# A change to a kernel

A Trainium2 kernel in raw Bass. Each change is traced through the code before it is run; then its result is given, and at the end why.

## The inputs

From the reference program:

~~~python
kernel_name = 'mk_gps_d1_gnn_r32_a1e355'
~~~

The reference program's inputs, by name, type and shape:

~~~text
x: float32 [3125, 256]
src: int32 [50000]
dst: int32 [50000]
edge_weight: float32 [50000]
L0_gnn_W: float32 [512, 256]
L0_gnn_b: float32 [256]
L0_mix_w_qkv: float32 [768, 256, 5]
L0_mix_bn_gamma: float32 [768]
L0_mix_bn_beta: float32 [768]
L0_mix_w_dw: float32 [768, 1, 5]
L0_mix_w_pw: float32 [768, 32, 1]
L0_mix_w_res: float32 [256, 512, 1]
L0_mix_b_res: float32 [256]
L0_ffn_Wr: float32 [256, 8]
L0_ffn_br: float32 [8]
L0_ffn_ln_g: float32 [8, 256]
L0_ffn_ln_b: float32 [8, 256]
L0_ffn_W1: float32 [8, 256, 1024]
L0_ffn_b1: float32 [8, 1024]
L0_ffn_W2: float32 [8, 1024, 256]
L0_ffn_b2: float32 [8, 256]
~~~

## The kernel

This version passes the check below. Parts that the changes do not touch are left out, as marked.

~~~python
from contextlib import ExitStack
import numpy as np
import concourse.bass as bass
from concourse import mybir
ALU = mybir.AluOpType
ACT = mybir.ActivationFunctionType
AX = mybir.AxisListType.X
F32 = mybir.dt.float32
BF16 = mybir.dt.bfloat16
F16 = mybir.dt.float16
I32 = mybir.dt.int32
I16 = mybir.dt.int16
ds = bass.ds
N, C, E = 3125, 256, 50000
T = 125
NT = N // T
EC = E // T
KC = 20
NK = EC // KC
GE = 32
NQ = GE
NF = 5
CODE = 0x3000
EG = 8
BG = 128 // GE
KG = (KC * T + 2 * NT * (GE - 1)) // GE
assert NK * KC == EC and KG <= 128
GM = (EC * T + NT * (GE - 1)) // GE
# ... lines 29 to 34 stand in the diff
RL = 3
BQ = 100
assert SB <= 2 * BQ and EU <= UP and UP % 12 == 0
SPARE = 2 * BQ * EG
MID = float(KG * GE // 2)
Q3 = 768
OC = Q3 // 128
NG = 16
TC = 500
NE, H = 8, 1024
TB = (2 * N + NE * 127) // 128
ZG = NE + 2
ZW = C + ZG
LA = [0, 3, 6, 9, 12, 13]
LN_ = 3
WIDE = 6
ROUND = 12582912.0
CEIL = 127.0 / 128 - 0.5 + 1.0 / 256
FLOOR = -0.5 + 1.0 / 256
SR = 8
YB = 5
AHEAD = 10
EARLY = 3
G0 = OC * 7
G1 = G0 + 9
GT = EU - 182
GH = 6
# ... lines 62 to 68 stand in the diff
    return (n - 1.0) / n - 0.5 + 0.5 / n
def down(n):
    return -0.5 + 0.5 / n
LN_EPS = 1e-5
MAXNORM = float(np.float32(1.0 - 1e-5))
REACH = float(np.arctanh(np.float64(MAXNORM)))
MIN_NORM = 1e-15
ATT_EPS = 1e-15
GR = 2 * RS
def need(eng, sem, count):
    if isinstance(count, int) and count <= 0:
        return
    eng.wait_ge(sem, count)
def over(eng, count, ring, body, ahead=0, peel=1):
    last = (count - ahead) // ring
    for t in range(min(peel * ring, count)):
        body(t, t % ring, t // ring)
    if last > peel:
        with eng.Fori(peel, last) as i:
            for s in range(ring):
                body(i * ring + s, s, i)
    for t in range(max(peel, last) * ring, count):
        body(t, t % ring, t // ring)
def tiles_to(k):
    return AHEAD + min((NT - AHEAD) * k // (NK - 1), NT - AHEAD)
def mark(seg):
    return G1 + (EU - GT - G1) * seg // SEG
def build(nc, io):
    with ExitStack() as ctx:
        def sb(name, shape, dt=F32):
            return ctx.enter_context(nc.sbuf_tensor(name, shape, dt))
        def sem(name):
            return ctx.enter_context(nc.semaphore(name))
        A = sb("arena_a", [128, OC * N])
        CC = sb("arena_c", [128, NT * C + 2 * N + GR * C])
        D = sb("arena_d", [128, 4 * H])
        ED = sb("arena_e", [128, 4 * H])
        X = sb("x", [128, NT, C])
# ... lines 107 to 114 left out
            def cut(n, dt=F32):
                a = area[:, at[0]:at[0] + n]
                at[0] += n
                return a if dt == F32 else a.bitcast(dt)
            return cut
        HC = A[:, :].rearrange("p (j n) -> p j n", j=OC)
        W1 = A[:, 0:NE * 2 * H].rearrange("p (e k h) -> p e k h", e=NE, k=2)
        b2s = A[:, NE * 2 * H:NE * 2 * H + NE * C].rearrange("p (e c) -> p e c", e=NE)
        ACC = CC[0:T, 2 * N:2 * N + NT * C].rearrange("p (t c) -> p t c", t=NT)
        S = CC[:, 0:2 * N]
        HT = S.rearrange("p (k n) -> p k n", k=2)
        R = CC[:, NT * C + 2 * N:]
        ring = R.rearrange("p (g c) -> p g c", g=GR)
        W2 = CC[:, 0:NE * 8 * C].rearrange("p (e k c) -> p e k c", e=NE, k=8)
        cut = cutter(small)
        iota, ident, ones = [cut(128) for _ in range(3)]
        pcol = cut(1)
        pcol2 = cut(1)
# ... lines 133 to 143 left out
         root) = [cut(NT)[0:T, :] for _ in range(18)]
        stats = cut(NT * 6)[0:T, :].rearrange("p (t k) -> p t k", t=NT)
        mean_, var_ = [cut(NT)[0:T, :] for _ in range(2)]
        prod = A[0:T, 0:NT * EC // 2].bitcast(F16).rearrange("p (t c k) -> p t c k", t=NT, c=KC)
        cut = cutter(A[:, NT * EC // 2:])
        same = cut((KC - 1) * EC // 2, BF16)[0:T, :].rearrange("p (s n) -> p s n", s=KC - 1)
        tile_c = cut(EC // 2, BF16)[0:T, :]
        pc = cut(EC)[0:T, :]
        e_q = cut(EC // 2, BF16)[0:T, :]
        member = A[0:T, NT * EC:NT * EC + NT * EC // 2].bitcast(BF16).rearrange("p (t c k) -> p t c k", t=NT, c=KC)
        cut = cutter(A)
        hotq = [cut(NQ * KC // 2, BF16)[0:T, :].rearrange("p (a q c) -> p a q c", q=NQ, c=2) for _ in range(2)]
        hotf = [cut(NF * NQ * KC // 2, BF16)[0:T, :].rearrange("p (a n c) -> p a n c", n=NF * NQ, c=2) for _ in range(2)]
        cut = cutter(A[:, 15000:])
        src_i, dst_i = [cut(EC, I32)[0:T, :] for _ in range(2)]
        w_e, src_f, tile_f, e1 = [cut(EC)[0:T, :] for _ in range(4)]
        zero = S[:, 3750:3750 + SPARE // BQ * GE * NF // 2]
        cut = cutter(A[:, 15000:])
        hotp = [cut(64 * KC, BF16)[0:T, :].rearrange("p (a n c) -> p a n c", n=128, c=4) for _ in range(2)]
        hb = [cut(C)[0:T, :] for _ in range(2)]
        ybuf = [cut(C)[0:T, :] for _ in range(2)] + [R[0:T, 2700 + C * s:2700 + C * s + C] for s in range(YB - 2)]
        cut = cutter(ED)
        field = cut(NF * EC // 2, BF16)[0:T, :].rearrange("p (f c) -> p f c", f=NF)
        iota_c = cut(128 * 4 // 2, BF16)[0:T, :].rearrange("p (n c) -> p n c", c=4)
        staged = cut(NK * GE * NF // 2)
        ebase = staged[0:T, 0:NT * NK // 2].bitcast(F16)
        stage = staged.bitcast(BF16).rearrange("p (k n) -> p k n", k=NK)
        didx = cut(NK, I32)
        keep_on = cut((NK - 1) * NT // 2 + 1, BF16)[:, 0:(NK - 1) * NT].rearrange("p (k t) -> p k t", t=NT)
        carry = [cut(GE * NF // 2, BF16)[0:NT, :] for _ in range(2)]
        gfirst_t = cut(NK)[0:NT, :]
        cut = cutter(ED[:, 3700:])
        trow, srow, nrow, orow = [cut(n, I32) for n in (UP // 4, UP // 3, UP // 3, NT)]
        cut = cutter(A[:, 5000:])
        kg = cut(2 * NT).rearrange("p (k t) -> p k t", k=2)
        rdiag = cut(2 * NT)[0:NT, :].rearrange("p (k t) -> p k t", k=2)
        rcol = cut(2)[0:NT, :]
        rlow = cut(NT)[0:NT, :]
# ... lines 182 to 188 stand in the diff
        iota_u, ubase, usb = [cut(UP) for _ in range(3)]
        ustep, ufrac, uneed = [cut(UP // 2, BF16)[0:NT, :] for _ in range(3)]
        usel = cut(UP, BF16).rearrange("p (q u) -> p q u", q=2)
        udiag = cut(4 * NT)[0:NT, :].rearrange("p (k t) -> p k t", k=4)
        ucol = cut(4)[0:NT, :]
        utile, uneed_f, upack = [cut(UP)[0:1, :] for _ in range(3)]
        place_hot = A[0:NT, 10000:10000 + NK * 64].bitcast(BF16).rearrange("p (k n) -> p k n", k=NK)
        cut = cutter(ED)
        recs_raw = cut(4 * 128 * NF // 2, BF16)[0:BQ, :].rearrange("p (q e f) -> p q e f", q=2, f=NF)
        wcols = cut(2 * UP)
        gix = cut(4 * BQ, I32)
        rowb = cut(UP, BF16)
        cut = cutter(ED)
        hot = [cut(T * 4, BF16).rearrange("p (n c) -> p n c", c=8) for _ in range(2)]
        cut = cutter(ED[:, 2656:])
        sel = [cut(T) for _ in range(SR)]
        cut = cutter(R)
        cut(2 * EC)
        gcmp = cut(NK * NT).rearrange("p (k t) -> p k t", k=NK)
        in_tile, in_chunk = [cut(NT * NK) for _ in range(2)]
        assert 2 * EC + 3 * NK * NT <= 2700
        cut = cutter(R[:, GR * C - 256:])
        ident_b, tri_b, ones_b = [cut(64, BF16) for _ in range(3)]
        ident_h = cut(64, F16)
        cut = cutter(R)
        pa, pb = [cut(EC)[0:T, :] for _ in range(2)]
        e_p = bn[0:T, 40:40 + EC // 2].bitcast(BF16)
        cut = cutter(D)
        ng, gcum, gcum2, gfirst, koff, delta = [cut(NT * NK) for _ in range(6)]
        tot_b = cut(NT * NK // 2, BF16)[0:T, :]
        dest, over_, spare, keep = [cut(NK) for _ in range(4)]
        dumped = cut(NK)
        ranked = cut(3 * NT).rearrange("p (k t) -> p k t", k=3)
        nblk, order = ranked[:, 0, :], ranked[:, 2, :]
        bcum = cut(NT)
        u4 = cut(4 * NT).rearrange("p (k t) -> p k t", k=4)
        ucum = cut(NT)
        cut = cutter(D)
# ... lines 227 to 231 left out
        cut = cutter(D)
        oT = [cut(500).rearrange("p (k n) -> p k n", k=4) for _ in range(2)]
        osq = cut(512)[0:T, :]
        cut = cutter(bn)
# ... lines 236 to 238 left out
        cut = cutter(S)
# ... lines 240 to 244 left out
        cut = cutter(D)
        zT = [cut(2 * T).rearrange("p (k n) -> p k n", k=2) for _ in range(2)]
        cut = cutter(D)
# ... lines 248 to 253 left out
        cut = cutter(D)
# ... lines 255 to 257 left out
        cut = cutter(node)
        xeT = [cut(2 * 128).rearrange("p (k n) -> p k n", k=2) for _ in range(2)]
        ysb = [cut(C) for _ in range(2)]
        cut = cutter(ED)
# ... lines 262 to 273 left out
        cut = cutter(bn)
# ... lines 275 to 281 left out
        ps = ctx.enter_context(nc.psum_tensor("ps", [128, 8, 512], F32))
# ... lines 283 to 291 left out
        dve_step, pool_step = sem("dve_step"), sem("pool_step")
# ... lines 293 to 296 left out
        mixed = sem("mixed")
# ... lines 298 to 308 left out
        landed, freed = sem("superblocks_landed"), sem("superblocks_free")
# ... lines 310 to 321 left out
        hot_ready, selm, g_mm, g_acc = sem("selection_hot"), sem("selection_ready"), sem("g_mm"), sem("g_acc")
# ... lines 323 to 330 left out
        w1_in, w2_in, b_in = sem("w1_in"), sem("w2_in"), sem("b_in")
# ... lines 332 to 340 left out
        def _(sp):
# ... lines 342 to 353 left out
            sp.dma_start(br[0:T, :], io["br"].partition_broadcast(T)).then_inc(ld_w, 16)
            sp.dma_start(b1T, io["b1T"]).then_inc(ld_w, 16)
            sp.dma_start(lng, io["ln_gT"].rearrange("(k p) e -> p k e", p=128)).then_inc(ld_w, 16)
            sp.dma_start(lnb, io["ln_bT"].rearrange("(k p) e -> p k e", p=128)).then_inc(ld_w, 16)
            y_t = io["y_d"].rearrange("(t p) c -> p t c", p=T)
            for t in range(NT):
                sp.wait_ge(y_ready, t + 1)
                sp.dma_start(y_t[:, t, :], ybuf[t % YB]).then_inc(y_out[t % YB], 16)
                if t == AHEAD + 4:
                    sp.wait_ge(u_steps, 1)
                    sp.wait_ge(e_dest, 1)
                    sp.dma_start(wq, io["w_qT"].rearrange("(k p) c -> p k c", p=128)).then_inc(ld_w, 16)
                    sp.dma_start(dw, io["w_dw"]).then_inc(ld_w, 16)
                    sp.dma_start(gamma, io["bn_gamma"]).then_inc(ld_w, 16)
                    sp.dma_start(beta, io["bn_beta"]).then_inc(ld_w, 16)
                    sp.dma_start(wres, io["w_resT"].rearrange("(k p) c -> p k c", p=128)).then_inc(ld_w, 16)
                    sp.dma_start(bres, io["b_res"].partition_broadcast(T)).then_inc(ld_w, 16)
            sp.wait_ge(e_scat, 16 * NK)
            sp.dma_start(recs_raw.rearrange("p q e f -> p q (e f)")[:, 0, :],
                         io["rec_d"][0:SPARE, :].rearrange("(q p g) n -> p q (g n)", q=2, p=BQ)[:, 0, :]).then_inc(recs_in, 16)
            sp.wait_ge(bd_zeroed, 1)
            for a in range(4):
                sp.dma_start(bd[32 * a:32 * a + 32, :, 32 * a:32 * a + 32],
                             io["w_pwT"].rearrange("k (j a c) -> k j a c", j=OC, a=4)[:, :, a, :]).then_inc(ld_bd, 16)
            def load_w2(e):
                sp.dma_start(W2[:, e, :, :], io["W2"][e]).then_inc(w2_in, 16)
            sp.wait_ge(u_rows, 1)
            left = {}
            for s in range(SB):
                d = s - (RS - RL)
                if d >= 0:
                    if d % 3 == 0:
                        packed = sp.value_load(nrow[0:1, d // 3:d // 3 + 1], min_val=0, max_val=2 ** 24 - 1)
                        for i in range(3):
                            left[d + i] = (packed >> 8 * i) & 255
                    sp.wait_ge(g_mm, sp.compute_val(left.pop(d) + 1))
                    sp.sem_inc(freed, 1)
                for b in range(2 * s, min(2 * s + 2, EB)):
# ... lines 392 to 399 stand in the diff
                t = 5 * u
# ... lines 401 to 411 stand in the diff
                load_w2(e)
            sp.dma_start(b2s, io["b2"].partition_broadcast(128)).then_inc(b_in, 16)
            out_t = io["out"][0:N, :].rearrange("(t p) c -> p t c", p=T)
            for u in range(5):
                t = 5 * u
                sp.dma_start(out_t[0:112, t:t + 5, :], X[0:112, t:t + 5, :]).then_inc(base_out, 16)
                sp.dma_start(out_t[112:T, t:t + 5, :], X[112:T, t:t + 5, :]).then_inc(base_out, 16)
        @block.gpsimd
        def _(pool):
            P = nc.gpsimd
            count = [0]
            def chain(ins):
                count[0] += 1
                ins.then_inc(pool_step, 1)
                pool.wait_ge(pool_step, count[0])
            P.iota(iota, [[1, 128]], base=0, channel_multiplier=0, allow_small_or_imprecise_dtypes=True).then_inc(pool_c, 1)
            P.iota(pcol, [[0, 1]], base=0, channel_multiplier=1, allow_small_or_imprecise_dtypes=True).then_inc(pool_c, 1)
            for mask, n in ((in_tile, NK), (in_chunk, NT)):
                m3 = mask.rearrange("p (a b) -> p a b", b=n)
                P.memset(m3[:, :, 0:1], 0.0).then_inc(pool_c, 1)
                P.memset(m3[:, :, 1:n], 1.0).then_inc(pool_c, 1)
            pool.wait_ge(ld_edges, 32)
            chain(P.tensor_copy(field[:, 2, :], w_e))
            chain(P.tensor_tensor(w_e, w_e, field[:, 2, :], ALU.subtract))
            chain(P.tensor_copy(field[:, 3, :], w_e))
            P.tensor_tensor(field[:, 4, :], w_e, field[:, 3, :], ALU.subtract).then_inc(e_field, 1)
            P.iota(pcol2, [[0, 1]], base=BQ, channel_multiplier=1, allow_small_or_imprecise_dtypes=True).then_inc(pool_c, 1)
            P.iota(spare, [[128, NK]], base=SPARE, channel_multiplier=1,
                   allow_small_or_imprecise_dtypes=True).then_inc(pool_c, 1)
            P.iota(iota_c, [[1, 128], [0, 4]], base=0, channel_multiplier=0, allow_small_or_imprecise_dtypes=True).then_inc(pool_c, 1)
            P.iota(iota_g, [[1, T], [0, 8]], base=0, channel_multiplier=0, allow_small_or_imprecise_dtypes=True).then_inc(pool_c, 1)
            P.memset(zero, 0.0).then_inc(zeroed, 1)
            pool.wait_ge(zeroed, 1)
            empty = zero.bitcast(I16).rearrange("p (b g e f) -> p b (g e) f", g=BG, e=GE, f=NF)
            for b in range(SPARE // BQ // BG):
                P.iota(empty[:, b, :, 0], [[1, 128]], base=CODE + 512 * b, channel_multiplier=0, allow_small_or_imprecise_dtypes=True).then_inc(zeroed, 1)
            kt = "p (k t) -> p k t"
            gfirst_k, gcum_k, koff_k, delta_k = [a.rearrange(kt, k=NK) for a in (gfirst, gcum, koff, delta)]
# ... lines 450 to 455 left out
            chain(P.tensor_tensor(spare, spare, places, ALU.subtract))
# ... lines 457 to 462 left out
            chain(P.tensor_tensor(delta_k, nblk.unsqueeze(1).to_broadcast([128, NK, NT]), step_k, ALU.subtract))
            P.tensor_copy(koff_k[:, :, 0:1], delta_k[:, :, 0:1])
            chain(P.tensor_tensor(koff_k[:, :, 1:NT], delta_k[:, :, 1:NT], delta_k[:, :, 0:NT - 1], ALU.subtract))
            chain(P.tensor_tensor(gcmp, gcmp, koff_k, ALU.mult))
            pool.sem_inc(e_offs, 1)
            P.iota(iota_u, [[1, UP]], base=0, channel_multiplier=0, allow_small_or_imprecise_dtypes=True).then_inc(pool_c, 1)
            for k in range(1, NK):
                P.tensor_scalar(place_hot[:, k, :], iota[0:NT, :], gfirst_t[:, k:k + 1], None, ALU.is_equal).then_inc(e_place, 1)
# ... lines 471 to 514 left out
        def _(pe):
# ... lines 516 to 581 left out
            nc.tensor.matmul(ps[:, 3, 0:UP], ones_b[0:NT, :], ustep, start=True, stop=True)
            nc.tensor.matmul(ps[:, 3, UP:2 * UP], ones_b[0:NT, :], ufrac, start=True, stop=True)
            nc.tensor.matmul(ps[:, 4, 0:UP], ones_b[0:NT, :], uneed, start=True, stop=True).then_inc(u_mm, 1)
# ... lines 585 to 595 left out
            for f in range(1, NF):
                for j in range(2):
                    for q in range(2):
                        mm = nc.tensor.matmul(ps[:, (1, 2, 5, 6)[f - 1], UP * j:UP * j + UP], recs_raw[:, q, 128 * j:128 * j + 128, f],
                                              usel[0:BQ, q, :], start=(q == 0), stop=(q == 1))
# ... lines 601 to 603 left out
            def sum_edges(u):
# ... lines 605 to 611 left out
                pe.wait_ge(landed, pe.compute_val(s + 1))
# ... lines 613 to 617 left out
                mm.then_inc(g_mm, 1)
# ... lines 619 to 692 left out
            for u in range(EU - GT, EU):
                sum_edges(u)
                if u == FIN:
# ... lines 696 to 704 left out
            for r in range(finished(EU - 5), NT):
                if r >= finished(EU - 3):
# ... lines 707 to 721 left out
            pe.wait_ge(w1_in, 16 * NE)
# ... lines 723 to 760 left out
        def _(act):
# ... lines 762 to 817 left out
            def select(b):
# ... lines 819 to 821 left out
                need(act, g_mm, (b - SR) // 2 + 1)
# ... lines 823 to 888 left out
                    sums_out(s)
                for b in range(2 * cut4[2], 2 * cut4[3]):
                    select(b + AH)
                if 2 <= s < NT + 2:
                    mix_copy(s - 2)
                for b in range(2 * cut4[3], 2 * cut4[4]):
                    select(b + AH)
                if s >= 3:
                    mix_store(s - 3)
            act.wait_ge(a_sq, NT)
            nc.scalar.activation(tmpa, o2, ACT.Sqrt).then_inc(row_out, 1)
            for t in range(NT):
                if t % 4 == 3:
                    for b in range(2 * (EU - GT + t // 4), 2 * (EU - GT + t // 4) + 2):
                        select(b + AH)
                act.wait_ge(ft_ready, t + 1)
                if t % 8 == 3:
                    act.dma_start(W2[:, t // 8, :, :], io["W2"][t // 8]).then_inc(w2_in, 16)
                need(act, f2_ready, t - 1)
                nc.scalar.activation(junk[t % 2].rearrange("p (q c) -> p q c", q=4), HC[0:T, 0:4, T * t:T * t + C // 4], ACT.Square,
                                     accum_out=f2[:, t:t + 1]).then_inc(f2_ready, 1)
            act.wait_ge(f2_ready, NT)
            nc.scalar.activation(tmpa, f2, ACT.Sqrt).then_inc(row_out, 1)
            act.wait_ge(row_in, 5)
            nc.scalar.activation(tmpb, tmpa, ACT.Tanh).then_inc(row_out, 1)
            def put_back(r):
                t = nc.s_assert_within(act.value_load(orow[0:1, r:r + 1], min_val=0, max_val=NT - 1), 0, NT - 1,
                                       skip_runtime_bounds_check_because="an order of the tiles")
                act.wait_ge(n_f, r + 1)
                nc.scalar.activation(X[0:T, ds(t, 1), :].rearrange("p a c -> p (a c)"), done_rows[r % 2], ACT.Copy).then_inc(n_x, 1)
            def turned(r):
                act.wait_ge(z_tr, r + 1)
                need(act, z_lg, r - 1)
                nc.scalar.activation(zT[r % 2], ps[:, r % 2, 0:256].rearrange("p (k n) -> p k n", k=2)[:, :, 0:T], ACT.Copy).then_inc(z_T, 1)
            for u in range(EU - GT + GH, EU):
                for b in range(2 * u, 2 * u + 2):
                    select(b + AH)
                for r in range(finished(u - 4), finished(u - 3)):
# ... lines 927 to 936 stand in the diff
                turned(r)
                if r >= finished(EU - 3):
                    put_back(r)
            act.wait_ge(row_in, 7)
            nc.scalar.activation(tmpb, tmpa, ACT.Sqrt).then_inc(row_out, 1)
            act.wait_ge(row_in, 8)
            nc.scalar.activation(e21, e21, ACT.Exp).then_inc(row_out, 1)
            for g in range(len(LA) - 1):
                n = LA[g + 1] - LA[g]
                act.wait_ge(l_hot, g + 1)
                nc.scalar.activation(owner[g % 2][:, 0:n, 1, :, :], owner[g % 2][:, 0:n, 0, :, :], ACT.Copy, scale=pone[0:T, :]).then_inc(l_own, 1)
            def gelu(b, s, r):
                need(act, m_g1, b + 1)
                need(act, m_gb, 3 * (b + 1))
                need(act, m_g2, b - 1)
                for j in range(8):
                    ins = nc.scalar.activation(gel[s % 2][:, 128 * j:128 * j + 128],
                                               psf[:, 1024 * (s % 2) + 128 * j:1024 * (s % 2) + 128 * j + 128], ACT.Gelu,
                                               bias=b1c[s % 2][:, j:j + 1])
                ins.then_inc(m_ge, 1)
                if not isinstance(b, int) or b >= 1:
                    y_copy(b - 1, (s + 3) % 4)
            def y_copy(b, s):
                need(act, m_g2, b + 1)
                need(act, m_wc, b + 1)
                need(act, added, 16 * (b - 1))
                nc.scalar.activation(ysb[s % 2], ps[:, 4 + s % 2, 0:C], ACT.Copy, scale=wcol[:, s:s + 1]).then_inc(m_y, 1)
            over(act, TB, 4, gelu)
            y_copy(TB - 1, (TB - 1) % 4)
        @block.vector
        def _(v):
            V = nc.vector
            count = [0]
            def chain(ins):
                count[0] += 1
                ins.then_inc(dve_step, 1)
                v.wait_ge(dve_step, count[0])
            V.memset(ones, 1.0)
# ... lines 975 to 979 left out
            V.tensor_scalar(ident_b, iota, pcol, None, ALU.is_equal)
            V.tensor_scalar(ident_h, iota, pcol, None, ALU.is_equal)
            V.tensor_scalar(ident, iota, pcol, None, ALU.is_equal)
# ... lines 983 to 987 left out
            for t in range(NT):
                hit = V.tensor_scalar(member[:, t, :, :].rearrange("p c k -> p (c k)"), tile_c, float(t), None, ALU.is_equal)
            hit.then_inc(e_mem, 1)
            V.memset(same[:, 0, 0:NK], 0.0)
            for d in range(1, KC):
                pair_ = V.tensor_tensor(same[:, d - 1, NK * d:EC], tile_c[:, NK * d:EC], tile_c[:, 0:EC - NK * d], ALU.is_equal)
            pair_.then_inc(e_pairs, 1)
            V.tensor_scalar(field[:, 1, :].bitcast(I16), src_i, float(CODE), None, ALU.add).then_inc(e_field, 1)
            v.wait_ge(ld_edges, 32)
            V.tensor_scalar(field[:, 0, :].bitcast(I16), dst_i, float(CODE), None, ALU.add).then_inc(e_field, 1)
# ... lines 998 to 1002 left out
            def layer_aggr():
                chain(V.tensor_tensor(tmpa, stats[:, :, 2], stats[:, :, 5], ALU.add))
                V.tensor_tensor(mean_, stats[:, :, 1], stats[:, :, 4], ALU.add)
                chain(V.tensor_tensor(tmpb, stats[:, :, 1], stats[:, :, 4], ALU.subtract))
# ... lines 1007 to 1019 left out
            V.scalar_tensor_tensor(tmpa, tmpa, float(C), rstd, ALU.mult, ALU.mult).then_inc(row_in, 1)
# ... lines 1021 to 1023 left out
            chain(V.tensor_tensor(delta, gcum2, ps[:, 2, 0:NT * NK], ALU.subtract))
# ... lines 1025 to 1039 left out
            chain(V.tensor_tensor(sq_s, sq_s, s1, ALU.subtract))
# ... lines 1041 to 1047 left out
            V.tensor_scalar(ng, gcum2, 1.0 / GE, up(GE), ALU.mult, ALU.add)
            chain(V.tensor_scalar(below, before_, 1.0 / GE, down(GE), ALU.mult, ALU.add))
            V.tensor_scalar(ng, ng, ROUND, -ROUND, ALU.add, ALU.add)
            chain(V.tensor_scalar(below, below, ROUND, -ROUND, ALU.add, ALU.add))
            chain(V.tensor_tensor(koff.rearrange("p (k t) -> p t k", k=NK), ng.rearrange(tk, t=NT), below.rearrange(tk, t=NT), ALU.subtract))
            chain(V.tensor_tensor_scan(gcum, in_chunk, koff, 0.0, ALU.mult, ALU.add))
            chain(V.tensor_tensor(gfirst, gcum, koff, ALU.subtract))
            chain(V.tensor_tensor(gcum2.rearrange(tk, t=NT), gfirst.rearrange("p (k t) -> p t k", k=NK), below.rearrange(tk, t=NT), ALU.subtract))
            chain(V.scalar_tensor_tensor(koff[0:T, :], gcum2[0:T, :], float(GE), before_[0:T, :], ALU.mult, ALU.add))
            chain(V.scalar_tensor_tensor(ebase, ps[0:T, 1, 0:NT * NK], -MID, koff[0:T, :], ALU.add, ALU.add))
            v.sem_inc(e_groups, 1)
            for u in range(5):
                V.tensor_tensor(prod[:, 5 * u:5 * u + 5, :, :], member[:, 5 * u:5 * u + 5, :, :],
                                ebase.rearrange(tk, t=NT)[:, 5 * u:5 * u + 5, :].unsqueeze(2).to_broadcast([T, 5, KC, NK]),
                                ALU.mult).then_inc(e_prod, 1)
            ng_t, below_t = ng.rearrange(tk, t=NT), below.rearrange(tk, t=NT)
            V.tensor_copy(kg[:, 1, :], ng_t[:, :, NK - 1])
            chain(V.scalar_tensor_tensor(kg[:, 0, :], ng_t[:, :, NK - 1], 32.0, iota[:, 0:NT], ALU.mult, ALU.add))
            keys, columns_ = kg[0:NT, 0, :], iota[0:NT, 0:NT]
            chain(V.tensor_tensor(rdiag, kg[0:NT, :, :], ident[0:NT, 0:NT].unsqueeze(1).to_broadcast([NT, 2, NT]), ALU.mult))
            chain(V.tensor_reduce(rcol, rdiag, AX, ALU.add))
            V.tensor_scalar(rrow[:, 0, :], keys, rcol[:, 0:1], rcol[:, 1:2], ALU.is_gt, ALU.mult)
            chain(V.tensor_scalar(rlow, keys, rcol[:, 0:1], None, ALU.is_lt))
            chain(V.tensor_reduce(rankc, rlow, AX, ALU.add))
            V.tensor_scalar(rrow[:, 1, :], columns_, rankc, rcol[:, 1:2], ALU.is_equal, ALU.mult)
            V.tensor_scalar(rrow[:, 2, :], columns_, rankc, pcol[0:NT, :], ALU.is_equal, ALU.mult).then_inc(e_rank, 1)
            chain(V.tensor_tensor(ng_t[:, :, 0:NK - 1], ng_t[:, :, 0:NK - 1], below_t[:, :, 1:NK], ALU.subtract))
            last_k = below[:, 0:(NK - 1) * NT].rearrange("p (k t) -> p k t", t=NT)
            chain(V.tensor_tensor(last_k, gcum_k[:, 0:NK - 1, :], ng.rearrange("p (t k) -> p k t", t=NT)[:, 0:NK - 1, :], ALU.mult))
            chain(V.tensor_scalar(keep_on, last_k, -1.0, pcol, ALU.add, ALU.is_equal))
            V.tensor_reduce(dumped[:, 0:NK - 1], keep_on, AX, ALU.add)
            own = in_chunk[0:NT, :].rearrange("p (k t) -> p k t", k=NK)
            chain(V.tensor_tensor(own, gfirst_k[0:NT, :, :], ident[0:NT, 0:NT].unsqueeze(1).to_broadcast([NT, NK, NT]), ALU.mult))
            chain(V.tensor_reduce(gfirst_t, own, AX, ALU.add))
            v.sem_inc(e_part, 1)
            def slots(lo, hi):
                cols = slice(KC * lo, KC * hi)
                chain(V.tensor_scalar(pa.rearrange("p (k c) -> p k c", k=NK)[:, lo:hi, :],
                                      ps[0:T, 3, 0:EC].rearrange("p (c k) -> p k c", c=KC)[:, lo:hi, :], MID, None, ALU.add))
                chain(V.tensor_scalar(pb[:, cols], pa[:, cols], 1.0 / GE, down(GE), ALU.mult, ALU.add))
                chain(V.tensor_scalar(e_p[:, cols], pb[:, cols], ROUND, -ROUND, ALU.add, ALU.add))
                chain(V.scalar_tensor_tensor(e_q[:, cols], e_p[:, cols], -float(GE), pa[:, cols], ALU.mult, ALU.add))
            def unit_steps():
                first, odd, whole, step = [u4[:, i, :] for i in range(4)]
                V.tensor_copy(orow[0:1, :], order[0:1, :])
# ... lines 1093 to 1105 stand in the diff
                V.tensor_scalar(ustep, iota_u[0:NT, :], ucol[:, 0:1], ucol[:, 3:4], ALU.is_ge, ALU.mult)
                V.tensor_scalar(ufrac, iota_u[0:NT, :], ucol[:, 0:1], ucol[:, 1:2], ALU.is_ge, ALU.mult)
                chain(V.tensor_scalar(uneed, iota_u[0:NT, :], ucol[:, 2:3], ucol[:, 1:2], ALU.is_ge, ALU.mult))
                v.sem_inc(u_steps, 1)
# ... lines 1110 to 1121 stand in the diff
                    chain(V.scalar_tensor_tensor(pk, a[:, :, 2], 256.0, a[:, :, 1], ALU.mult, ALU.add))
                    chain(V.scalar_tensor_tensor(out[0:1, :], pk, 256.0, a[:, :, 0], ALU.mult, ALU.add))
                by4 = utile.rearrange("p (a d) -> p a d", d=4)
                pk = upack[:, 0:UP // 4]
                chain(V.scalar_tensor_tensor(pk, by4[:, :, 3], 32.0, by4[:, :, 2], ALU.mult, ALU.add))
                chain(V.scalar_tensor_tensor(pk, pk, 32.0, by4[:, :, 1], ALU.mult, ALU.add))
                chain(V.scalar_tensor_tensor(trow[0:1, :], pk, 32.0, by4[:, :, 0], ALU.mult, ALU.add))
                v.sem_inc(u_rows, 1)
            v.wait_ge(e_slot, 1)
            v.wait_ge(e_field, 3)
            v.wait_ge(pool_c, 10)
            slots(0, 2)
            v.wait_ge(e_ranked, 1)
            chain(V.tensor_copy(ranked.rearrange("p k t -> p (k t)"), ps[:, 1, 0:3 * NT]))
            v.sem_inc(e_small, 1)
            for k in range(NK):
                cols = slice(KC * k, KC * k + KC)
                h = k % 2
                need(v, e_mm, k - 1)
                V.tensor_tensor(hotp[h], e_p[:, cols].rearrange("p (a c) -> p a c", c=4).unsqueeze(2).to_broadcast([T, KC // 4, 128, 4]),
                                iota_c.unsqueeze(1).to_broadcast([T, KC // 4, 128, 4]), ALU.is_equal)
                two = [T, KC // 2, NQ, 2]
                chain(V.tensor_tensor(hotq[h], e_q[:, cols].rearrange("p (a c) -> p a c", c=2).unsqueeze(2).to_broadcast(two),
                                      iota_c[:, 0:NQ, 0:2].unsqueeze(1).to_broadcast(two), ALU.is_equal))
                for f in range(NF):
                    last = V.tensor_tensor(hotf[h][:, :, NQ * f:NQ * f + NQ, :], hotq[h],
                                           field[:, f, cols].rearrange("p (a c) -> p a c", c=2).unsqueeze(2).to_broadcast(two), ALU.mult)
                last.then_inc(e_hot, 1)
                if k == 1:
                    slots(2, NK)
                    v.sem_inc(e_read, 1)
                    v.wait_ge(e_offs, 1)
                    chain(V.tensor_reduce(dest, gcmp, AX, ALU.add))
                    chain(V.tensor_tensor(dest, dest, keep, ALU.mult))
                    V.tensor_tensor(didx, dest, spare, ALU.add).then_inc(e_dest, 1)
                if k == 2:
                    unit_steps()
            unit_rows()
# ... lines 1160 to 1166 stand in the diff
            bias(0, HB)
            v.wait_ge(e_tr, 1)
            gix4 = gix.rearrange("p (q n) -> p q n", q=4)
            V.tensor_scalar(gix4, psf[:, 0:256].bitcast(I16).rearrange("p (q n) -> p q n", q=4)[:, :, 0:BQ], -float(CODE), 0.0,
                            ALU.add, ALU.max).then_inc(gix_ready, 1)
            v.wait_ge(e_tr, 2)
            by_unit = "p (u j) -> p j u"
            w2_, row2 = wcols.rearrange(by_unit, j=2), rowb.rearrange(by_unit, j=2)
            row_codes = ps[:, 1, 0:2 * UP].bitcast(I16).rearrange("p (j u h) -> p j u h", j=2, h=2)[:, :, :, 1]
            parts = [ps[:, k, 0:2 * UP].rearrange("p (j u) -> p j u", j=2) for k in (2, 5, 6)]
            V.tensor_tensor(row2, row_codes, ubase.unsqueeze(1).to_broadcast([128, 2, UP]), ALU.subtract)
            chain(V.tensor_copy(w2_, parts[0]))
            chain(V.tensor_tensor(w2_, w2_, parts[1], ALU.add))
            chain(V.tensor_tensor(w2_, w2_, parts[2], ALU.add))
            v.wait_ge(gix_ready, 1)
            v.sem_inc(e_rec, 3)
            def hots(n):
                if 8 * n >= EN:
                    return
                need(v, selm, min(8 * (n - 1), EN))
                V.tensor_tensor(hot[n % 2], rowb[:, 8 * n:8 * n + 8].unsqueeze(1).to_broadcast([128, T, 8]), iota_g,
                                ALU.is_equal).then_inc(hot_ready, 1)
            hots(0)
            hots(1)
            bias(HB, NT)
            v.wait_ge(acc_init, 2)
            rows = {}
            def digits(u):
                if u % 4 or u >= EU:
                    return
                packed = v.value_load(trow[0:1, u // 4:u // 4 + 1], min_val=0, max_val=32 ** 4 - 1)
                for i in range(min(4, EU - u)):
                    rows[u + i] = v.compute_val((packed >> 5 * i) & 31)
            def add_sums(u):
                if u == 0:
                    digits(0)
                t = nc.s_assert_within(rows.pop(u), 0, NT - 1,
# ... lines 1204 to 1206 left out
                v.wait_ge(g_mm, u + 1)
# ... lines 1208 to 1237 left out
            V.tensor_tensor(bnb, beta, bnb, ALU.subtract).then_inc(bn_ready, 1)
# ... lines 1239 to 1298 left out
            for t in range(NT):
                f = HC[0:T, 0:4, T * t:T * t + C // 4]
                V.scalar_tensor_tensor(f, f, cc_[:, t:t + 1], bres4, ALU.mult, ALU.add).then_inc(ft_ready, 1)
                if t % 4 == 3:
                    add_sums(EU - GT + t // 4)
            done = EU - GT + GH
            v.wait_ge(row_out, 6)
            V.tensor_scalar(tmpa, tmpa, MIN_NORM, None, ALU.max).then_inc(row_in, 1)
            add_sums(done)
            v.wait_ge(row_out, 7)
            v.wait_ge(row_in, 5)
            chain(V.reciprocal(tmpa, tmpa))
            chain(V.tensor_scalar(tmpb, tmpb, MAXNORM, None, ALU.min))
            chain(V.tensor_tensor(tmpb, tmpb, tmpa, ALU.mult))
            v.wait_ge(ft_ready, NT)
            X4 = X[0:T, :, :].rearrange("p t (q c) -> p t q c", q=4)
            for t in range(NT):
                V.scalar_tensor_tensor(X4[:, t, :, :], HC[0:T, 0:4, T * t:T * t + C // 4], tmpb[:, t:t + 1], X4[:, t, :, :],
                                       ALU.mult, ALU.add).then_inc(mix_added, 1)
                if t % 4 == 3:
                    add_sums(done + 1 + t // 4)
            v.wait_ge(mix_added, NT)
            v.sem_inc(mixed, 1)
            def finish_rows(r):
                t = nc.s_assert_within(v.value_load(orow[0:1, r:r + 1], min_val=0, max_val=NT - 1), 0, NT - 1,
                                       skip_runtime_bounds_check_because="an order of the tiles")
                rows_, sums = [a[0:T, ds(t, 1), :].rearrange("p a c -> p (a c)") for a in (X, ACC)]
                v.wait_ge(g_acc, settled(r) + 1)
                need(v, z_tr, r - 1)
                need(v, n_x, r - 1)
                need(v, n_v, r - 1)
                V.scalar_tensor_tensor(done_rows[r % 2], sums, 0.0, rows_, ALU.max, ALU.add).then_inc(n_f, 1)
            def row_stats(r):
                t = nc.s_assert_within(v.value_load(orow[0:1, r:r + 1], min_val=0, max_val=NT - 1), 0, NT - 1,
                                       skip_runtime_bounds_check_because="an order of the tiles")
                v.wait_ge(n_f, r + 1)
                V.bn_stats(stats[:, ds(t, 1), :].rearrange("p a k -> p (a k)"), done_rows[r % 2]).then_inc(n_v, 1)
            for u in range(done + 1 + GH, EU):
                add_sums(u)
                for r in range(finished(u - 1), finished(u)):
                    if r >= 1:
                        row_stats(r - 1)
# ... lines 1341 to 1346 stand in the diff
            V.tensor_copy(iota_4, iota[0:T, :].unsqueeze(2).to_broadcast([T, 128, 4]))
            V.memset(slot_p, 0.0)
            V.memset(slot_q, 0.0)
            V.memset(wrap, 1.0)
            chain(V.memset(tile_b, 0.0))
            V.memset(wrap.rearrange("p (e t) -> p e t", e=NE)[:, :, 0:1], 0.0)
            V.tensor_copy(tile_b[:, 0:2 * NT].rearrange("p (t c) -> p t c", c=2), iota[0:T, 0:NT].unsqueeze(2).to_broadcast([T, NT, 2]))
            V.tensor_scalar(emin, iota[0:T, 0:NE], -100.0, None, ALU.add)
            V.tensor_scalar(pone, pcol, 1.0, None, ALU.add)
            chain(V.tensor_scalar(ppad, pcol, float(N + 1), None, ALU.add))
            v.wait_ge(row_out, 8)
            chain(V.reciprocal(rstd, tmpb))
            chain(V.tensor_tensor(tmpa, var_, rstd, ALU.mult))
            chain(V.tensor_tensor(tmpa, tmpa, rstd, ALU.mult))
            V.tensor_scalar(tmpa, tmpa, LN_EPS, None, ALU.add).then_inc(row_in, 1)
            lift = [T, NT, NE]
            part = logit0.rearrange("p (t e) -> p t e", t=NT)
            v.wait_ge(z_lg, 1)
            v.wait_ge(selm, EN)
            v.wait_ge(g_mm, EU)
            chain(V.tensor_tensor(part, mean_.unsqueeze(2).to_broadcast(lift),
                                  ps[0:T, 3, 0:NE].unsqueeze(1).to_broadcast(lift), ALU.mult))
            chain(V.tensor_tensor(part, part, rstd.unsqueeze(2).to_broadcast(lift), ALU.mult))
            chain(V.tensor_tensor(part, br[0:T, :].unsqueeze(1).to_broadcast(lift), part, ALU.subtract))
            v.wait_ge(z_lg, NT)
            chain(V.tensor_tensor(lg, ps[0:T, 5, 0:NT * NE].rearrange("p (t e) -> p t e", t=NT), rstd.unsqueeze(2).to_broadcast(lift), ALU.mult))
            chain(V.tensor_tensor(lg, lg, part, ALU.add))
            eidx = iota[0:T, 0:NE].unsqueeze(1).to_broadcast(lift)
            eneg = emin.unsqueeze(1).to_broadcast(lift)
            def best(values, m, idx, hot):
                chain(V.tensor_reduce(m, values, AX, ALU.max))
                chain(V.tensor_tensor(t1, values, m.unsqueeze(2).to_broadcast(lift), ALU.is_equal))
                chain(V.scalar_tensor_tensor(t1, t1, -100.0, eidx, ALU.mult, ALU.add))
                chain(V.tensor_reduce(idx, t1, AX, ALU.min))
                chain(V.tensor_tensor(hot, eneg, idx.unsqueeze(2).to_broadcast(lift), ALU.is_equal))
            best(lg, m1, i1, oh1)
            chain(V.scalar_tensor_tensor(cand, oh1, -3e38, lg, ALU.mult, ALU.add))
            best(cand, m2, i2, oh2)
            V.tensor_tensor(msum_b.rearrange("p (e t) -> p t e", e=NE), oh1, oh2, ALU.add).then_inc(routed, 1)
            V.tensor_tensor(e21, m2, m1, ALU.subtract).then_inc(row_in, 1)
# ... lines 1387 to 1397 left out
            V.tensor_tensor(pos, cs, ps[0:T, 0, 0:200], ALU.subtract)
            chain(V.tensor_tensor(adj8, bend, bexp, ALU.subtract))
# ... lines 1400 to 1411 left out
            def slot_lists(g):
                need(v, l_mm, g - 1)
                sp_, n = columns(slot_p, g)
                V.tensor_tensor(lists[g % 2][:, 0:n, :, :], sp_.to_broadcast([T, n, 128, 4]),
                                iota_4.unsqueeze(1).to_broadcast([T, n, 128, 4]), ALU.is_equal)
                sq_, n = columns(slot_q, g)
                V.tensor_tensor(owner[g % 2][:, 0:n, 0, :, :], sq_.to_broadcast([T, n, TB, 4]),
                                iota_4[:, 0:TB, :].unsqueeze(1).to_broadcast([T, n, TB, 4]), ALU.is_equal).then_inc(l_hot, 1)
# ... lines 1420 to 1444 left out
            chain(V.scalar_tensor_tensor(lcol, ps[:, 2, TB:2 * TB], float(T), ocol, ALU.mult, ALU.add))
            chain(V.tensor_scalar(ocol, ocol, 0.0, ppad, ALU.is_equal, ALU.mult))
            V.tensor_scalar(fetch, lcol, -1.0, 0.0, ALU.add, ALU.max)
            V.scalar_tensor_tensor(home, lcol, -1.0, ocol, ALU.add, ALU.add).then_inc(l_idx, 1)
            def expert_in(b, s, first=False):
# ... lines 1450 to 1455 left out
                V.tensor_copy(W1b[h], W1[:, ds(e, 1), :, :].rearrange("p e k h -> p (e k) h")).then_inc(m_w1, 1)
# ... lines 1457 to 1459 left out
                if first:
# ... lines 1461 to 1478 left out
            v.wait_ge(w1_in, 16 * NE)
            expert_in(0, 0, first=True)
# ... lines 1481 to 1492 left out
INPUTS = ["x", "src", "dst", "edge_weight", "gnn_W", "gnn_b", "w_qT", "bn_gamma", "bn_beta", "w_dw", "w_pwT",
          "w_resT", "b_res", "Wr", "br", "ln_gT", "ln_bT", "W1", "b1T", "W2", "b2"]
def kernel(x, src, dst, edge_weight, L0_gnn_W, L0_gnn_b, L0_mix_w_qkv, L0_mix_bn_gamma, L0_mix_bn_beta,
# ... lines 1496 to 1507 left out
    arrays, io = {}, {}
# ... lines 1509 to 1511 left out
        io[name] = nc.dram_tensor("in_" + name, a.shape, mybir.dt.from_np(a.dtype), kind="ExternalInput").ap()
    io["out"] = nc.dram_tensor("out", (N + 128, C), F32, kind="ExternalOutput").ap()
    io["y_d"] = nc.dram_tensor("y_d", (N, C), F32, kind="Internal").ap()
    io["rec_d"] = nc.dram_tensor("rec_d", (SPARE + NK * 128, GE * NF), BF16, kind="Internal").ap()
# ... lines 1516 to 1518 left out
~~~

## The check

Each version is built for the chip and then run in the instruction-level simulator with its race detector on. The run must end, and the outputs must be finite and agree with the reference within bounds. A version can fail by a data race, a semaphore race, a deadlock, NaN or inf, wrong values, a read of memory that it has not written, or a refusal by the build. The simulator fills memory that was never written with NaN and refuses most reads of bytes that still belong to an earlier tile. The race detector takes semaphore waits and drains, with what follows from them, as order. Queue order serves between TensorE's matmuls and transposes, except in the row-tile case below; on another engine it does not order a compute instruction's write after an earlier compute instruction's read, whatever the distance. It also counts as data races, when nothing orders them, two engines on one PSUM bank and 32-partition quadrant, reads included; two matmuls from different row tiles of one tiling mode into one bank and quadrant; and two Pool instructions in which different Q7 cores both read or both write the same 16 partitions, the cores being counted from each operand's start partition. A wait on an engine's compute instruction covers its earlier compute instructions. Most reads of SBUF or PSUM bytes last written under another tensor's name are refused, padding included.

## Change 1, to the kernel above

~~~diff
--- before.py
+++ after.py
@@ -29,6 +29,7 @@
 EB = -(-GM // BG)
 SB = -(-GM // EG)
 EU = SB + NT - 1
+LEAST = -(-E // GE)
 EN = 2 * EU
 UP = 228
 RS = 8
@@ -62,7 +63,7 @@
 SEG = NT + 3
 FIN = EU - GT + 15
 def settled(r):
-    return min((r + 1) * GM // NT // EG + r, EU - 1)
+    return EU - 1 - (NT - 1 - r) * LEAST // (NT * EG)
 def finished(u):
     return sum(1 for r in range(NT) if max(settled(r), FIN + r) <= u)
 def up(n):
@@ -182,7 +183,7 @@
         rankc = cut(1)[0:NT, :]
         rsum = cut(3 * NT // 2 + 1, F16)[0:NT, 0:3 * NT]
         rrow = rsum.rearrange("p (k t) -> p k t", k=3)
-        base0, order0 = [cut(1) for _ in range(2)]
+        base0, order0, idle = [cut(1) for _ in range(3)]
         done_rows = [node[0:T, C * s:C * s + C] for s in (2, 3)]
         ones_h = A[:, 18584:18648].bitcast(F16)
         cut = cutter(A[:, 11500:])
@@ -392,8 +393,7 @@
                     sp.wait_ge(gth[b % GR], 16 * (b // GR + 1))
                 sp.sem_inc(landed, 1)
             sp.wait_ge(mixed, 1)
-            sp.wait_ge(g_mm, EU)
-            for e in range(2, NE):
+            for e in range(NE):
                 sp.dma_start(W1[:, e, :, :], io["W1"][e]).then_inc(w1_in, 16)
             z_t = io["z_d"].rearrange("(t p) c -> p t c", p=T)
             for u in range(5):
@@ -401,11 +401,11 @@
                 sp.wait_ge(n_x, NT)
                 sp.dma_start(z_t[0:112, t:t + 5, 0:C], X[0:112, t:t + 5, :]).then_inc(z_out, 16)
                 sp.dma_start(z_t[112:T, t:t + 5, 0:C], X[112:T, t:t + 5, :]).then_inc(z_out, 16)
-            for e in (7, 3, 4):
-                load_w2(e)
             sp.wait_ge(g_ready, 1)
             sp.dma_start(z_t[0:112, :, C:ZW], gates[0:112, :, :]).then_inc(g_out, 16)
             sp.dma_start(z_t[112:T, :, C:ZW], gates[112:T, :, :]).then_inc(g_out, 16)
+            for e in (3, 4, 7):
+                load_w2(e)
             sp.wait_ge(xs_in[0], 16)
             sp.wait_ge(xs_in[1], 16)
             for e in (5, 6):
@@ -927,10 +927,6 @@
                     turned(r)
                 for r in range(finished(u - 3), finished(u - 2)):
                     put_back(r)
-                if u == FIN + 4 or u == FIN + 12:
-                    e = 0 if u == FIN + 4 else 1
-                    act.wait_ge(mixed, 1)
-                    act.dma_start(W1[:, e, :, :], io["W1"][e]).then_inc(w1_in, 16)
             act.wait_ge(row_in, 6)
             nc.scalar.activation(tmpb, tmpa, ACT.Sqrt).then_inc(row_out, 1)
             for r in range(finished(EU - 4), NT):
@@ -1093,13 +1089,15 @@
                 V.tensor_copy(order0, order[:, 0:1])
                 V.tensor_scalar(base0, order[:, 0:1], float(T), float(CODE), ALU.mult, ALU.add)
                 V.tensor_tensor(step[:, 0:NT - 1], order[:, 1:NT], order[:, 0:NT - 1], ALU.subtract)
-                V.tensor_scalar(step[:, NT - 1:NT], order[:, NT - 1:NT], -1.0, float(NT), ALU.mult, ALU.add)
+                V.memset(step[:, NT - 1:NT], 0.0)
                 chain(V.tensor_tensor_scan(bcum, ranked[:, 1, :], ranked[:, 1, :], 0.0, ALU.add, ALU.max))
                 chain(V.tensor_scalar(whole, bcum, 1.0 / EG, down(EG), ALU.mult, ALU.add))
                 chain(V.tensor_scalar(whole, whole, ROUND, -ROUND, ALU.add, ALU.add))
                 chain(V.scalar_tensor_tensor(odd, whole, float(EG), bcum, ALU.mult, ALU.is_lt))
                 chain(V.tensor_tensor_scan(ucum, odd, odd, 0.0, ALU.add, ALU.max))
                 chain(V.tensor_tensor(first, whole, ucum, ALU.add))
+                chain(V.tensor_scalar(idle, first[:, NT - 1:NT], -1.0, float(EU), ALU.mult, ALU.add))
+                chain(V.tensor_scalar(first, first, idle, None, ALU.add))
                 chain(V.tensor_tensor(udiag, u4[0:NT, :, :], ident[0:NT, 0:NT].unsqueeze(1).to_broadcast([NT, 4, NT]), ALU.mult))
                 chain(V.tensor_reduce(ucol, udiag, AX, ALU.add))
                 v.wait_ge(pool_c, 11)
@@ -1110,12 +1108,13 @@
             def unit_rows():
                 v.wait_ge(u_mm, 1)
                 V.tensor_scalar(ubase, ps[:, 3, 0:UP], float(T), base0, ALU.mult, ALU.add)
-                V.tensor_scalar(utile, ps[0:1, 3, 0:UP], order0[0:1, :], NT - 1.0, ALU.add, ALU.min)
-                V.tensor_tensor(uneed_f, iota_u[0:1, :], ps[0:1, 4, 0:UP], ALU.add)
-                chain(V.tensor_tensor(usb, iota_u, ps[:, 3, UP:2 * UP], ALU.subtract))
-                chain(V.tensor_scalar(usb, usb, SB - 1.0, None, ALU.min))
+                V.tensor_scalar(utile, ps[0:1, 3, 0:UP], order0[0:1, :], None, ALU.add)
+                V.scalar_tensor_tensor(uneed_f, iota_u[0:1, :], idle[0:1, :], ps[0:1, 4, 0:UP], ALU.add, ALU.add)
+                chain(V.scalar_tensor_tensor(usb, iota_u, idle, ps[:, 3, UP:2 * UP], ALU.subtract, ALU.subtract))
                 V.tensor_scalar(usel[:, 0, :], usb, pcol, None, ALU.is_equal)
-                V.tensor_scalar(usel[:, 1, :], usb, pcol2, None, ALU.is_equal)
+                V.tensor_scalar(uneed_f, uneed_f, EU - 1.0, None, ALU.min)
+                chain(V.tensor_scalar(usel[:, 1, :], usb, pcol2, None, ALU.is_equal))
+                chain(V.tensor_scalar(usb[0:1, :], usb[0:1, :], 0.0, SB - 1.0, ALU.max, ALU.min))
                 by3 = [a[0:1, :].rearrange("p (a d) -> p a d", d=3) for a in (usb, uneed_f)]
                 for a, out in zip(by3, (srow, nrow)):
                     pk = upack[:, 0:UP // 3]
@@ -1160,7 +1159,7 @@
             v.wait_ge(ld_g, 48)
             v.wait_ge(acc_ready, NT)
             v.wait_ge(e_scat, 16 * NK)
-            HB = NT // 2
+            HB = NT // 3
             def bias(lo, hi):
                 V.tensor_tensor(ACC[:, lo:hi, :], ACC[:, lo:hi, :], bg[0:T, :].unsqueeze(1).to_broadcast([T, hi - lo, C]),
                                 ALU.add).then_inc(acc_init, 1)
@@ -1341,6 +1340,7 @@
                     finish_rows(r)
             row_stats(NT - 1)
             v.wait_ge(n_v, NT)
+            v.wait_ge(landed, SB)
             layer_aggr()
             V.tensor_scalar(tmpa, var_, LN_EPS, None, ALU.add).then_inc(row_in, 1)
             V.tensor_scalar(late, iota[0:T, 0:T], pcol[0:T, :], None, ALU.is_le)
~~~

### Trace

1. The hunks in order.
 - `LEAST` is a new constant, ceil(50000/32) = 1563.
 - `settled(r)` gets a new formula. It feeds `finished` and the `g_acc` wait.
 - `idle` is a new `cut(1)` in the cutter at `A[:, 5000:]`.
 - SP drops `sp.wait_ge(g_mm, EU)` and loads all eight `W1[e]` itself.
 - SP moves `W2` 3, 4, 7 behind `g_ready`.
 - ACT loses its two `W1` loads and a `mixed` wait.
 - `unit_steps`: the last `step` becomes 0, and `first` is shifted by `idle`.
 - `unit_rows`: `utile`, `uneed_f`, `usb` and `usel` are rewritten.
 - `HB` goes from 12 to 8.
 - Vector gains `v.wait_ge(landed, SB)`.

2. Constants. EC = 400, NK = 20, GM = 50775//32 = 1586, SB = 199, EU = 223, EN = 446, UP = 228, GT = 41, EU-GT = 182, FIN = 197. GR = 16 follows from RS = 8.

3. What does `first` mean? `bcum` is the inclusive group sum in rank order. `whole` is floor(bcum/8), since 8k+7 gives k+0.4375 and rounds to k. `odd` flags a remainder. So `first[r] = whole + ucum` is the exclusive end unit of rank r. The last end is at most 199+24 = 223, so `idle = EU - first[24]` is not negative. It is at most 223-196 = 27. After the shift the last end is 223, and the idle units come first.

4. Unit tables for u < idle. `ustep` is 0, so `utile` = order0, a valid tile. `usb` = u - idle is negative, so both `usel` planes are zero. The matmuls then give 0 weights, and row code 0 minus (T*tile + 0x3000) is far below 0, so no hot entry matches `iota_g`. The sum added to tile order0 is zero, from finite data. `srow` uses the clamp to 0..198, so PE waits `landed >= 1` for such a unit. That closes.

5. Middle and last units. For u = idle+k, `usb` = k minus the odd ends passed. Both sides are shifted equally, so the superblock is the same one as in the old layout. Units 223..227 are padding. There the last step of 0 keeps `utile` at order[24] ≤ 24, so removing the min is harmless. Columns 446 and 447 reach `hots`, and their `usb` may select an empty record row, which comes from the zeroed/iota-filled `rec_d`. Rows run to 199 in `usel[0:BQ]`, and larger values match nothing. All of it is finite.

6. `uneed_f` is indexed by superblock, and `whole` is not shifted. The last unit of superblock s is s + odd ends with whole ≤ s + idle, which is what is written. Superblocks past the real ones would exceed 222, but `EU - 1.0` clamps them. SP then waits g_mm ≤ 223, which PE reaches. Each entry is under 256, so the three-way packing holds.

7. Order among the Vector writes.
 - `idle` is chained after `first`, and the in-place shift is chained after `idle`.
 - `udiag` comes after that.
 - The step memset precedes the same chains, and a wait covers earlier instructions.
 - `uneed_f` is written before the chained `usb`, and its in-place min comes after that.
 - The chained `usel[:,1]` covers both `usel` reads of `usb` before `usb[0:1]` is overwritten.
 
 Each `scalar_tensor_tensor` has one PSUM tensor input plus a [P,1] pointer, which is within the PSUM page's limit of one PSUM tensor input per VectorE instruction.

8. Where does `idle` lie? 50+50+2+25+1+38 = 166, so base0, order0 and idle sit at A columns 5166, 5167 and 5168. `hotq`/`hotf` end at 640+3200 = 3840 and `hotp` starts at 15000, so the k loop does not touch it. `place_hot` is at 10000. `same` covered the address earlier, for the pair matmuls. `idle` is written at k == 2, after `v.wait_ge(e_slot, 1)`. The PE lines behind `e_slot` are left out, but columns 5166 and 5167 lie in the same `same` row and are written in the same function. Later overwriters of A must already clear the reads of `order0` in `unit_rows`. The reads of `idle` follow those at once, ahead of `u_rows`.

9. Is `settled` a true bound? `rlow` counts smaller keys, so rank ascends with group count. The tiles after rank r hold at least (24-r)/25 of at least 1563 groups. Their units number at least groups/8, because the units after the end are ceil(b24/8) - floor(br/8) or more. So tile r's last unit is ≤ 222 - floor((24-r)*1563/200). Values: r = 0 gives 35, r = 15 gives 152, r = 20 gives 191, r = 23 gives 215, r = 24 gives 222. The old formula would be too early for right-aligned units, and the new one is right. `finished` uses max(settled, 197+r): r = 23 gives 220 and r = 24 gives 222, as with the old formula (213 and 222). So the schedules of PE, ACT and Vector do not move. In `finish_rows`, the g_acc wait of settled+1 is at most u+1, and `add_sums(u)` was issued just before it. No hang.

10. Does the ring deadlock? SP lands s after the last unit of superblock s-5, and that unit precedes any unit of s. Idle units need only superblock 0. At the end `left` ≤ 222. It closes.

11. Trailing gathers. Earlier, the clamped trailing units made PE wait for landed = SB. Now PE may finish after about 196 superblocks, while gathers still write the ring and read `gix` in ED. The guard is `v.wait_ge(landed, SB)`, before the Vector writes for the router. Can it hang? All `add_sums` are issued before it, SP's waits need only g_mm ≤ 223, and `landed` is raised by SP alone. No cycle, and no ambiguous wait.

12. `W1` loads without the g_mm wait. They write A 0..16383 after `mixed`. `mixed` follows Vector's last HC reads, and through `row_out` 6 and 7 it follows ACT's `f2` squares. The edge matmuls use `sel` in ED and the ring in CC, not A. The waiters shown need 16*NE = 128, and SP now posts 8*16 = 128. The removed ACT wait on `mixed` guarded only its DMAs. `put_back` still waits `n_f`, which Vector raises after `mixed`.

13. `W2` loads. Slices 3 and 4 cover CC 6144..10239, which is ACC and the tail of S. Slice 7 covers 14336..16383, in the ring. `n_x` = 25 needs n_f 25, which needs g_acc 223, which needs g_mm 223, so PE's ring reads and the ACC reads are done. SP itself waited on every `gth` in its loop, so the gathers have landed. The identity tiles begin at 12650+3840 = 16490, above the slice. `g_ready` does not need these weights in any printed line, and the total stays at eight loads. The `w2_in` wait lines are left out, so nothing rests on them.

14. `HB` = 8: bias(0,8) and bias(8,25) cover every tile once, and `acc_init` still reaches 2 before the first `add_sums`.

15. Weighing. No fault was found. The riskiest new access is the late gathers' use of the ring and of `gix` after PE has finished. It is closed by `v.wait_ge(landed, SB)` for Vector and by SP's own `gth` waits for the `W2` load. The remaining doubt lies in the unprinted layout of S, ED and the expert phase. The forecast is a pass.

Verdict before the run: it passes the check (chance of passing: 80 in 100).

### Result

The version passed the check. It also gave the right result on a Trainium2 chip.

## Why change 1 passed

A near version failed with a data race:

~~~text
RaceCondition: Single-core race (core 0)
WRITE(arena_e) without proper synchronization with prior op READ(arena_e) that updates gathered10 to 400, but this WRITE only waited on gathered10 >= 384.
Prior Instruction I-4320 :  PL DMACopy out=[dt.float32@arena_c_set+15210:[[16746, 128], [1, 256]]] in=[dt.float32@y_d_set:[[256, 3125], [1, 256]], dt.int32@arena_e_set+2033:[[4096, 128], [1, 1]], R[Pool_last_index_4318]] queue=qPoolDynamic mode=Copy oob_is_err=True cce_op=AluOpType.bypass single_packet=False ant_dge_precooked=False  update:S[gathered10]+=16
[cut]
~~~

From that version to this one:

~~~diff
--- before.py
+++ after.py
@@ -1341,4 +1341,5 @@
             row_stats(NT - 1)
             v.wait_ge(n_v, NT)
+            v.wait_ge(landed, SB)
             layer_aggr()
             V.tensor_scalar(tmpa, var_, LN_EPS, None, ALU.add).then_inc(row_in, 1)
~~~

The easiest break lies in the unit layout. `first` is shifted by `idle`, so the unused units now come first, each aimed at superblock 0 by the clamp on `usb`. The last matmuls follow real work, and that work can end before superblock `SB - 1`, since `GM` is only an upper bound. `g_mm` at `EU` therefore no longer shows that every gather has finished.

The near version shows this. The gather into arena_c+15210 is ring slot 10, because R starts at 12650 and 2560 = 10*256. It raises `gathered10` to 400, its 25th use, so b = 394, in superblock 197 of 0 to 198. It reads `gix`, which occupies arena_e columns 1736 to 2135. The later write to arena_e was ordered only behind a count of 384, the slot's previous use. The writer is cut from the message; likely it is a Vector write of the router phase.

`v.wait_ge(landed, SB)` closes it: SP raises `landed` only after `sp.wait_ge(gth[b % GR], 16 * (b // GR + 1))`. The wait cannot hang, because all `add_sums` are issued before it and SP needs `g_mm` no higher than 223. The rule comes from the message, and the DMA page agrees: only the full completion increment shows that a DMA is done.

The trace in hindsight. The forecast was right. Step 11 decided it: it named the trailing gathers, their read of `gix` in ED, and the line that guards them; its "about 196 superblocks" fits a late gather in superblock 197. One sentence of step 6 is loose: if the last tile ends inside a superblock, its formula gives 223 for that superblock although the last unit is 222, so the `EU - 1.0` clamp acts on that real superblock too; no conclusion rests on it. Recounted and correct: `EU` 223, `idle` at most 27, `settled` 35, 152, 191, 215 and 222, columns 5166 to 5168, eight `W1` and eight `W2` loads, `HB` 8. Step 5 leaned on the unprinted filling of `rec_d`, step 8 on the lines behind `e_slot`, and step 13 left the `w2_in` waits open. The pass settles those doubts for the checked inputs; the right result on the chip is a separate finding.

To carry over. When a schedule moves its idle units from the end to the front, check whether the last consumer count still implies that every producer DMA has completed. If it does not, look for a wait on those completions before the buffers they read, index lists included, are reused.
